# A change to a kernel

A Trainium2 kernel in raw Bass. Each change is traced through the code before it is run; then its result is given, and at the end why.

## The inputs

From the reference program:

~~~python
kernel_name = 'mk_conv_preact_d1_conv_nchw128_r4_14a504'
_drawn_inputs = setup_inputs
def setup_inputs(seed: int=0):
    np.random.seed(seed)
    _w = jnp.asarray
    def _rec_inputs():
        import jax
        import jax.numpy as jnp
        _gk = jax.random.key(seed)
        x = -0.0003957 + 1 * jax.random.normal(jax.random.fold_in(_gk, 1), (32, 32, 56, 56), jnp.float32)
        return x
    x = _rec_inputs()
    def _L0_conv_setup():
        import jax, jax.numpy as jnp
        import numpy as np
        DILATED_KS = (7, 7)
        SCALING = 1.0
        GROUPS = 1
        STRIDE = (1, 1)
        PADDING = (3, 3)
        def construct_kernel(weight, P):
            Hk, Wk = DILATED_KS
            lim_h, lim_w = (Hk // 2, Wk // 2)
            O, Cg, K = weight.shape
            ph = jnp.clip(P[0] * SCALING, -lim_h, lim_h) + lim_h
            pw = jnp.clip(P[1] * SCALING, -lim_w, lim_w) + lim_w
            ih = jnp.floor(ph).astype(jnp.int32)
            iw = jnp.floor(pw).astype(jnp.int32)
            rh = ph - ih
            rw = pw - iw
            cidx = jnp.broadcast_to(jnp.arange(Cg)[:, None], (Cg, K))
            kern = jnp.zeros((O, Cg, Hk, Wk), dtype=weight.dtype)
            corners = [(0, 0, (1 - rh) * (1 - rw)), (0, 1, (1 - rh) * rw), (1, 0, rh * (1 - rw)), (1, 1, rh * rw)]
            for di, dj, frac in corners:
                kern = kern.at[:, cidx, ih + di, iw + dj].add(weight * frac[None], mode='drop')
            return kern
        key = jax.random.key(seed)
        k1, k2, k3, k4 = jax.random.split(key, 4)
        x = jax.random.normal(k1, (32, 32, 56, 56), dtype=jnp.float32)
        weight = jax.random.normal(k2, (32, 32, 9), dtype=jnp.float32) * 0.05
        P = jax.random.normal(k3, (2, 32, 9), dtype=jnp.float32)
        bias = jax.random.normal(k4, (32,), dtype=jnp.float32) * 0.05
        return {'x': x, 'weight': weight, 'P': P, 'bias': bias}
    _L0_conv_all = _L0_conv_setup()
    _L0_conv_in = {k: v for k, v in _L0_conv_all.items() if k in ('weight', 'P', 'bias')}
    del _L0_conv_all
    return {'x': x, 'L0_conv_weight': _L0_conv_in['weight'], 'L0_conv_P': _L0_conv_in['P'], 'L0_conv_bias': _L0_conv_in['bias']}
def setup_inputs(seed=0):
    import zlib
    import numpy as np
    out = dict(_drawn_inputs(seed))
    spreads = {}
    factors = {}
    for name, (base, spread) in spreads.items():
        noise = np.random.default_rng([zlib.crc32(name.encode()), seed]).standard_normal(out[name].shape)
        drawn = base * np.exp(spread * noise) if base else spread * noise
        out[name] = jnp.asarray(drawn.astype(out[name].dtype))
    for name, factor in factors.items():
        out[name] = (out[name] * factor).astype(out[name].dtype)
    return out
~~~

## The kernel

This version passes the check below. Parts that the changes do not touch are left out, as marked.

~~~python
import concourse.bass as bass
from concourse import mybir
from contextlib import ExitStack
BATCH, CH, SIDE = 32, 32, 56
TAPS = 7
POINTS = 9
GROUPS = 4
ROWS = SIDE // GROUPS
PER = 2
UNITS = BATCH // PER
PLANE = ROWS * SIDE
PAD = TAPS // 2
WPAD = 64
QW = SIDE // 4
QS = QW + 1
N = PER * ROWS * QW
SLOTS = ROWS + 1
XLINES = PER * SLOTS
HALF = 64
X_SCALE = 256.0
W_SCALE = 2048.0
EPS = 1e-5
RING = 4
WINDOW = (2, 1, 0, 3)
STREAMS = [(1, 1), (1, 0), (1, 2), (0, 1), (0, 0), (0, 2), (2, 1), (2, 0), (2, 2)]
NS = len(STREAMS)
BATCHES = [(0, 1), (1, 2), (3, 1), (4, 2), (6, 1), (7, 2)]
THIRDS = 3
DIFFS = 4
NORMS = 2
OUTS = 7
NEWTON = 6
DMA = 16
LOAD = PER * GROUPS * DMA
SHIFTS = GROUPS * DMA
CHUNKS = 3
CP = CH * CHUNKS
def build(nc, x, weight, P, bias, out):
    fp32 = mybir.dt.float32
    fp16 = mybir.dt.float16
    i32 = mybir.dt.int32
    ALU = mybir.AluOpType
    ACT = mybir.ActivationFunctionType
    AX = mybir.AxisListType
    ctx = ExitStack()
    with ctx:
        def sb(name, shape, dt):
            return ctx.enter_context(nc.sbuf_tensor(name, shape, dt))
        def ps(name, shape):
            return ctx.enter_context(nc.psum_tensor(name, shape, fp32))
        def sem(name):
            return ctx.enter_context(nc.semaphore(name))
        xraw = sb("xraw", [128, RING * PER, PLANE], fp32)
        junk = sb("junk", [128, 2, PER, PLANE], fp16)
        moments = sb("moments", [128, 2 * PER], fp32)
        ssq = moments[:, 0:PER]
        xsum = moments[:, PER:2 * PER]
        negmean = sb("negmean", [128, PER], fp32)
        var = sb("var", [128, PER], fp32)
# ... lines 60 to 62 left out
        scale = sb("scale", [128, PER], fp32)
# ... lines 64 to 66 left out
        e = sb("e", [128, 3, 2, XLINES, QS], fp32)
        xs = sb("xs", [128, 2, NS, 2, SLOTS, QS, PER], fp16)
        xb = sb("xb", [128, 2, NS, 2, SLOTS, QS, PER], fp16)
        m11 = sb("m11", [128, N], fp32)
        eo = sb("eo", [128, N, 2], fp32)
        part = sb("part", [128, 2, N, 2], fp32)
        result = sb("result", [128, 2, PER * PLANE], fp32)
        wnat = sb("wnat", [CH, CH * POINTS], fp32)
        pts = sb("pts", [CP, 2, CHUNKS], fp32)
        offs = sb("offs", [CP, 24], fp32)
# ... lines 77 to 83 stand in the diff
        kern = sb("kern", [128, 4, 2, 2, HALF], fp32)
# ... lines 85 to 94 stand in the diff
        ps_x = ps("ps_x", [128, 2, 512])
        ps_y = ps("ps_y", [128, 2, 512])
        ps_s = ps("ps_s", [128, 512])
        ps_stat = ps("ps_stat", [128, 512])
# ... lines 99 to 109 stand in the diff
        folded = sem("folded")
        var_ready = sem("var_ready")
        std_ready = sem("std_ready")
# ... lines 113 to 116 left out
        hi_ready = sem("hi_ready")
        lo_ready = sem("lo_ready")
        conv_done = sem("conv_done")
        m11_ready = sem("m11_ready")
        seeded = sem("seeded")
# ... lines 122 to 131 stand in the diff
        edges_zeroed = sem("edges_zeroed")
        hats = sem("hats")
# ... lines 134 to 143 stand in the diff
        filt_summed = sem("filt_summed")
        whi_ready = sem("whi_ready")
        wlo_ready = sem("wlo_ready")
        marked = sem("marked")
        block = ctx.enter_context(nc.Block())
        def image(r, m):
            return xraw[:, r * PER + m, :]
# ... lines 151 to 169 stand in the diff
            return QS - 1 if STREAMS[s] in ((1, 1), (1, 2), (2, 1), (2, 2)) else QS
        def stream(s, par, count):
            i, j = STREAMS[s]
            if j != 1:
                return e[:, i].rearrange("p s (m n) q -> p s m (n q)", m=PER)
            src = xn[:, par, 0] if i == 1 else d[:, i // 2]
            return src[:, :, 1:2 * width(s):2].rearrange("p (m n) q -> p m n q", m=PER)
# ... lines 177 to 190 left out
        def two_phases(flat, k):
            return flat.rearrange("p (n k) -> p n k", k=4)[:, :, k::2]
        SUMS = [((1, 2), 0, 1), ((3, 4), 3, 3)]
        PURE = [(0, 4), (1, 7)]
        def filters(n):
            if n == 0:
                return sums4[:, 4:5], slice(0, 1)
# ... lines 198 to 209 stand in the diff
        def _(sp):
            def load(u, r, groups=range(GROUPS)):
                for m in range(PER):
                    for g in groups:
                        fetch(sp, u, r, m, g)
            def store(u, par):
                sp.wait_ge(combined, OUTS * u + OUTS)
                for m in range(PER):
# ... lines 218 to 223 stand in the diff
            load(2, 2)
            load(3, 3)
            with sp.Fori(0, UNITS // RING - 1) as it:
                for h in range(RING):
                    u = it * RING + h
                    sp.wait_ge(seeded, 2 * u + 2)
                    sp.wait_ge(last_group_normalised, NORMS * u + NORMS)
# ... lines 231 to 234 left out
            last_store(sp, 0)
            for par in range(2):
                sp.wait_ge(stored[par], LOAD * (UNITS // 2))
        @block.scalar
        def _(act):
            for m in range(PER):
# ... lines 241 to 252 stand in the diff
                act.wait_ge(negmean_ready, u + 1)
                if not isinstance(u, int) or u > 0:
                    act.wait_ge(folded, var_fold(u - 1))
                for m in range(PER):
                    last = act.activation(junk[:, r % 2, m, :], image(r, m), ACT.Square, bias=negmean[:, m:m + 1],
                                          accum_out=ssq[:, m:m + 1])
                last.then_inc(ssq_ready, 1)
            def root(u):
                act.wait_ge(var_ready, u + 1)
                act.activation(std[:, :], var[:, :], ACT.Sqrt).then_inc(std_ready, 1)
            def normalise(u, r, first=False):
                act.wait_ge(newton, NEWTON * (u + 1))
                if not first:
                    act.wait_ge(differenced, DIFFS * (u - 1))
                    act.wait_ge(hi_ready, NS * (u - 1))
                    act.wait_ge(lo_ready, NS * (u - 1))
                for m in range(PER):
                    act.activation(xn[0:96, r % 2, :, SLOTS * m + 1:SLOTS * m + 1 + ROWS, 1:1 + SIDE // 2],
                                   image(r, m)[0:96, :].rearrange("p (n w k) -> p k n w", n=ROWS, k=2),
                                   ACT.Identity, bias=offset[0:96, m:m + 1],
                                   scale=scale[0:96, m:m + 1]).then_inc(normalised, 1)
            def high(u, par, s, count, first=False):
                if s == 0:
                    act.wait_ge(normalised, NORMS * (u + 1))
                    act.wait_ge(last_group_normalised, NORMS * (u + 1))
                else:
                    act.wait_ge(differenced, DIFFS * u + {1: 1, 3: 2, 4: 3, 6: 2, 7: 4}[s])
                if not first:
                    act.wait_ge(conv_done, NS * (u - 2) + s + count)
                act.activation(halves(par, 0, s, count), stream(s, par, count), ACT.Copy).then_inc(hi_ready, count)
            def middle(u, first=False):
                act.wait_ge(conv_done, NS * u + 1)
                if not first:
                    act.wait_ge(combined, OUTS * (u - 1) + 1)
                act.activation(m11[:, :], bank(0), ACT.Identity, bias=biascol[:, 0:1],
# ... lines 288 to 346 stand in the diff
            for h in range(RING):
                u = UNITS - RING + h
                step(u, h, (u + 3) // RING, u + 1 < UNITS, u + 2 < UNITS, u + 3 < UNITS)
            last_store(act, 1)
        @block.vector
        def _(dve):
# ... lines 353 to 362 stand in the diff
                dve.reciprocal(rinv[:, :], std[:, :]).then_inc(newton, 1)
                dve.wait_ge(newton, k + 1)
                dve.tensor_tensor(rtmp[:, :], rinv[:, :], rinv[:, :], ALU.mult).then_inc(newton, 1)
                dve.wait_ge(newton, k + 2)
                dve.tensor_tensor(rtmp[:, :], rtmp[:, :], var[:, :], ALU.mult).then_inc(newton, 1)
                dve.wait_ge(newton, k + 3)
                dve.tensor_scalar(rtmp[:, :], rtmp[:, :], -0.5 * X_SCALE, 1.5 * X_SCALE,
                                  ALU.mult, ALU.add).then_inc(newton, 1)
# ... lines 371 to 374 left out
                dve.tensor_tensor(scale[:, :], rtmp[:, :], rinv[:, :], ALU.mult).then_inc(newton, 1)
                dve.wait_ge(newton, k + 5)
                dve.tensor_tensor(offset[:, :], scale[:, :], negmean[:, :], ALU.mult).then_inc(newton, 1)
            def less(o, x0, shift, x1):
                dve.tensor_tensor(o, both(x0, shift), both(x1, 0), ALU.subtract).then_inc(differenced, 1)
            def odd_differences(u, par):
                dve.wait_ge(normalised, NORMS * (u + 1))
                dve.wait_ge(last_group_normalised, NORMS * (u + 1))
                less(e[:, 1], xn[:, par, 0, :, 0:2 * QS:2], 2, xn[:, par, 0, :, 1:2 * QS:2])
            def differences(u, par):
                half = 2 * QS + 1
                dve.wait_ge(normalised, NORMS * (u + 1))
                dve.wait_ge(last_group_normalised, NORMS * (u + 1))
                even = xn[:, par, 1, :, 0:half]
                before = bass.AP(tensor=even.tensor, offset=even.offset - 1, ap=even.ap)
                less(d[:, :, :, 0:half], before, 1, xn[:, par, 0, :, 0:half])
            def second_differences(u, i):
                dve.wait_ge(differenced, DIFFS * u + 2)
                less(e[:, i], d[:, i // 2, :, 0:2 * QS:2], 2, d[:, i // 2, :, 1:2 * QS:2])
            def low(u, par, s, count):
                dve.wait_ge(hi_ready, NS * u + s + count)
                dve.tensor_tensor(halves(par, 1, s, count), stream(s, par, count), halves(par, 0, s, count),
                                  ALU.subtract).then_inc(lo_ready, count)
            def add(o, psum, x):
                dve.scalar_tensor_tensor(o, psum, scales[:, 1:2], x, ALU.mult, ALU.add).then_inc(combined, 1)
            def twice(ap):
                return ap.unsqueeze(2).broadcast_to([128, N, 2])
            def outs_0(u):
                dve.wait_ge(conv_done, NS * u + 3)
                dve.wait_ge(m11_ready, u + 1)
                add(eo[:, :, :], pair_of(ps_eo), twice(m11[:, :]))
            def outs_1(u):
                dve.wait_ge(conv_done, NS * u + 4)
                dve.wait_ge(combined, OUTS * u + 1)
                add(part[:, 0], twice(bank(3)), eo[:, :, :])
            def outs_2(u, par, nth):
                dve.wait_ge(conv_done, NS * u + 6)
                dve.wait_ge(combined, OUTS * u + 2)
                dve.wait_ge(stored[par], LOAD * nth)
                for m in range(PER):
                    add(two_phases(result[:, par, PLANE * m:PLANE * (m + 1)], 0), pair_of(ps_x)[:, m::PER],
                        part[:, 0, m::PER])
            def outs_3(u):
                dve.wait_ge(conv_done, NS * u + 7)
                dve.wait_ge(combined, OUTS * u + 1)
                add(part[:, 1], twice(bank(6)), eo[:, :, :])
            def outs_4(u, par):
                dve.wait_ge(conv_done, NS * u + 9)
                dve.wait_ge(combined, OUTS * u + 5)
                for m in range(PER):
                    add(two_phases(result[:, par, PLANE * m:PLANE * (m + 1)], 1), pair_of(ps_y)[:, m::PER],
                        part[:, 1, m::PER])
            def step(u, h, nth, nxt, stats, early):
# ... lines 428 to 454 left out
            dve.memset(zeros[:, :], 0.0).then_inc(zeros_built, 1)
# ... lines 456 to 458 left out
            dve.memset(ones[:, :], 1.0).then_inc(ones_built, 1)
            dve.memset(xn[:, :, :, :, 0:1], 0.0).then_inc(xn_zeroed, 1)
            dve.memset(xn[:, :, :, :, 1 + SIDE // 2:WPAD // 2], 0.0).then_inc(xn_zeroed, 1)
            for par in range(2):
                dve.memset(xn[:, par, :, ::SLOTS, 1:1 + SIDE // 2], 0.0).then_inc(xn_zeroed, 1)
                dve.memset(xn[96:128, par, :, ROWS::SLOTS, 1:1 + SIDE // 2], 0.0).then_inc(xn_zeroed, 1)
            dve.wait_ge(points_loaded, 2 * DMA)
# ... lines 466 to 468 left out
            for a, b, t in ((0, 16, 0), (16, 24, 1)):
                dve.scalar_tensor_tensor(hat[:, :, a:b], pts[:, t, :].unsqueeze(2).broadcast_to([CP, CHUNKS, b - a]),
                                         float(PAD), offs[:, a:b].unsqueeze(1).broadcast_to([CP, CHUNKS, b - a]),
                                         ALU.add, ALU.add).then_inc(hats, 1)
            dve.wait_ge(hats, 3)
            dve.scalar_tensor_tensor(hat[:, :, :], hat[:, :, :], -1.0, hat[:, :, :], ALU.mult, ALU.min
                                     ).then_inc(hats, 1)
            dve.wait_ge(hats, 4)
            dve.tensor_scalar(hat[:, :, :], hat[:, :, :], 1.0, 0.0, ALU.add, ALU.max).then_inc(hats, 1)
# ... lines 478 to 518 stand in the diff
                dve.wait_ge(whi_ready, n + 1)
                src, dst = filters(n)
                dve.tensor_tensor(flat(w[:, 1, dst]), flat(src), flat(w[:, 0, dst]), ALU.subtract
# ... lines 522 to 550 stand in the diff
            for h in range(4):
                u = UNITS - 4 + h
# ... lines 553 to 563 stand in the diff
            for n in range(8):
                j, q = n // 2, n % 2
                pool.memset(offs[:, 16 + n:17 + n], -float(4 * q + j)).then_inc(offs_built, 1)
            pool.memset(own[:, :], 0.0).then_inc(own_built, 1)
            for n in range(CHUNKS):
# ... lines 569 to 598 stand in the diff
                    pool.wait_ge(differenced, DIFFS * (u - 1))
                    pool.wait_ge(hi_ready, NS * (u - 1))
                    pool.wait_ge(lo_ready, NS * (u - 1))
                for m in range(PER):
                    pool.tensor_scalar(xn[96:128, u % 2, :, SLOTS * m:SLOTS * m + ROWS, 1:1 + SIDE // 2],
                                       image(u % RING, m)[96:128, :].rearrange("p (n w k) -> p k n w", n=ROWS, k=2),
                                       scale[96:128, m:m + 1], offset[96:128, m:m + 1], ALU.mult, ALU.add
                                       ).then_inc(last_group_normalised, 1)
# ... lines 607 to 638 stand in the diff
                pe.wait_ge(sum_ready, u + 1)
                pe.wait_ge(negmean_ready, u)
                fold_columns(PER, 2 * PER)
            def variance(u):
                pe.wait_ge(ssq_ready, u + 1)
                fold_columns(0, PER)
            def both_moments(u, mean_too=True):
                pe.wait_ge(ssq_ready, u + 1)
                pe.wait_ge(var_ready, u)
                if mean_too:
# ... lines 649 to 678 stand in the diff
                pe.wait_ge(lo_ready, NS * u + s + 1)
                into = bank(s).rearrange("p (n q) -> p n q", n=ROWS)
                order = [(n, q, t) for n in range(3) for q in range(2 if s < NS - 1 else 1) for t in range(2)]
                fresh = s not in (4, 5, 7, 8)
                for c, (n, q, t) in enumerate(order):
                    if n == 2 and order[c - 1][0] == 1:
                        pe.wait_ge(wlo_ready, FILTER_OF[s])
# ... lines 686 to 691 stand in the diff
                                         moving.rearrange("p n q m -> p n (q m)"),
# ... lines 693 to 699 stand in the diff
                    if s == 2 and not first:
# ... lines 701 to 709 stand in the diff
                    if s == 7:
# ... lines 711 to 717 stand in the diff
            for h in range(4):
                u = UNITS - 4 + h
                step(u, u % 2, u // 2, u + 2 < UNITS, u + 3 < UNITS)
# ... lines 721 to 734 left out
~~~

## The check

Each version is built for the chip and then run in the instruction-level simulator with its race detector on. The run must end, and the outputs must be finite and agree with the reference within bounds. A version can fail by a data race, a semaphore race, a deadlock, NaN or inf, wrong values, a read of memory that it has not written, or a refusal by the build. The simulator fills memory that was never written with NaN and refuses most reads of bytes that still belong to an earlier tile.

## Change 1, to the kernel above

~~~diff
--- before.py
+++ after.py
@@ -77,7 +77,6 @@
         hat = sb("hat", [CP, CHUNKS, 24], fp32)
         ident = sb("ident", [CH, CH], fp32)
         eye = sb("eye", [128, 128], fp32)
-        fold = sb("fold", [128, 128], fp32)
         own = sb("own", [CP, CH], fp32)
         diag = sb("diag", [CP, CHUNKS, 16, CH], fp32)
         cols = sb("cols", [CP, CHUNKS, 8, CH], fp32)
@@ -85,10 +84,11 @@
         sums4 = sb("sums4", [128, 5, 2, 2, HALF], fp32)
         w = sb("w", [128, 2, NS, 2, 2, HALF], fp16)
         wmax = sb("wmax", [CH, 1], fp32)
-        srow = sb("srow", [1, 5], fp32)
+        wmaxes = sb("wmaxes", [CH, 128], fp32)
+        power = sb("power", [128, 2], fp32)
         scales = sb("scales", [128, 3], fp32)
         biascol = sb("biascol", [128, 1], fp32)
-        ones = sb("ones", [1, 128], fp32)
+        ones = sb("ones", [CH, 128], fp32)
         unused = sb("unused", [1, 1], fp32)
         zeros = sb("zeros", [128, 512], fp16)
         ps_eo = ps("ps_eo", [128, 2, 512])
@@ -99,11 +99,13 @@
         var_ps = ps_stat[:, 0:PER]
         mean_ps = ps_stat[:, PER:2 * PER]
         x_loaded = [sem(f"x_loaded_{r}") for r in range(RING)]
+        first_image = sem("first_image")
         stored = [sem("stored_even"), sem("stored_odd")]
         weights_loaded = sem("weights_loaded")
         points_loaded = sem("points_loaded")
         bias_loaded = sem("bias_loaded")
         shifted = [[sem(f"shifted_{'even' if par == 0 else 'odd'}_{b}") for b in range(THIRDS)] for par in range(2)]
+        shifted_pure = [sem(f"shifted_pure_{b}") for b in range(THIRDS)]
         sum_ready = sem("sum_ready")
         negmean_ready = sem("negmean_ready")
         ssq_ready = sem("ssq_ready")
@@ -122,10 +124,8 @@
         combined = sem("combined")
         eye_built = sem("eye_built")
         own_built = sem("own_built")
-        fold_built = sem("fold_built")
         offs_built = sem("offs_built")
         ones_built = sem("ones_built")
-        ident_built = sem("ident_built")
         zeros_built = sem("zeros_built")
         xn_zeroed = sem("xn_zeroed")
         ends_zeroed = sem("ends_zeroed")
@@ -134,10 +134,11 @@
         diag_ready = sem("diag_ready")
         cols_ready = sem("cols_ready")
         weights_turned = sem("weights_turned")
+        ident_built = sem("ident_built")
         wmax_ready = sem("wmax_ready")
-        wmax_row = sem("wmax_row")
-        srow_step = sem("srow_step")
-        scales_in_psum = sem("scales_in_psum")
+        wmax_spread = sem("wmax_spread")
+        wmax_in_psum = sem("wmax_in_psum")
+        power_step = sem("power_step")
         scales_ready = sem("scales_ready")
         kern_in_psum = sem("kern_in_psum")
         kern_ready = sem("kern_ready")
@@ -151,19 +152,22 @@
         def dram_rows(t, u, m, g):
             return t[bass.ds(u * PER + m, 1), :, GROUPS - 1 - g::GROUPS, :].rearrange("m c n w -> (m c) n w")
         def fetch(queue, u, r, m, g):
+            early = isinstance(u, int) and u == 0 and m == 0
             queue.dma_start(image(r, m)[32 * g:32 * g + 32, :].rearrange("c (n w) -> c n w", w=SIDE),
-                            dram_rows(x, u, m, g)).then_inc(x_loaded[r], DMA)
+                            dram_rows(x, u, m, g)).then_inc(first_image if early else x_loaded[r], DMA)
+        def loaded(r, nth):
+            return LOAD * nth + (LOAD // PER if r == 0 else LOAD)
         def mean_fold(u):
-            return (1, 3)[u] if isinstance(u, int) and u < 2 else u + 2
+            return (1, 3, 5)[u] if isinstance(u, int) and u < 3 else u + 3
         def var_fold(u):
-            return 2 if isinstance(u, int) and u == 0 else u + 3
+            return (2, 4)[u] if isinstance(u, int) and u < 2 else u + 4
         def put(queue, u, par, m, g):
             queue.dma_start(dram_rows(out, u, m, g),
                             result[32 * g:32 * g + 32, par, PLANE * m:PLANE * (m + 1)].rearrange(
                                 "c (n w) -> c n w", w=SIDE)).then_inc(stored[par], DMA)
         def last_store(queue, first):
-            queue.wait_ge(combined, OUTS * UNITS)
             for m in range(PER):
+                queue.wait_ge(combined, OUTS * UNITS - 1 + m)
                 for g in (first, first + 2):
                     put(queue, UNITS - 1, (UNITS - 1) % 2, m, g)
         def width(s):
@@ -198,12 +202,12 @@
             if n == 1:
                 return sums4[:, 0:2], slice(1, 3)
             if n == 2:
+                return sums4[:, 2:4], slice(3, 7, 3)
+            if n == 3:
                 return kern[:, 0::2], slice(4, 6)
-            if n == 3:
-                return sums4[:, 2:4], slice(3, 7, 3)
             return kern[:, 1::2], slice(7, 9)
         FILTER_STEPS = 5
-        FILTER_OF = (1, 2, 2, 4, 3, 3, 4, 5, 5)
+        FILTER_OF = (1, 2, 2, 3, 4, 4, 3, 5, 5)
         def flat(ap):
             return ap.rearrange("p s a b c -> p s (a b c)")
         @block.sync
@@ -218,6 +222,7 @@
                     for g in range(GROUPS):
                         put(sp, u, par, m, g)
             load(0, 0, (0, 1))
+            sp.wait_ge(first_image, LOAD // PER)
             load(1, 1)
             sp.dma_start(biascol[:, :], bias.rearrange("(a c b) -> a c b", a=1, b=1)
                          .broadcast_to([GROUPS, CH, 1])).then_inc(bias_loaded, DMA)
@@ -241,12 +246,16 @@
                 for g in (2, 3):
                     fetch(act, 0, 0, m, g)
             act.wait_ge(ones_built, 1)
-            act.activation(unused[:, :], ones[:, 0:1], ACT.Sqrt)
+            act.activation(unused[:, :], ones[0:1, 0:1], ACT.Sqrt)
             def sums(u, r, nth):
-                act.wait_ge(x_loaded[r], LOAD * (nth + 1))
-                if not isinstance(u, int) or u > 0:
+                if isinstance(u, int) and u == 0:
+                    act.wait_ge(first_image, LOAD // PER)
+                else:
+                    act.wait_ge(x_loaded[r], loaded(r, nth))
                     act.wait_ge(folded, mean_fold(u - 1))
                 for m in range(PER):
+                    if m and isinstance(u, int) and u == 0:
+                        act.wait_ge(x_loaded[r], loaded(r, nth))
                     last = act.activation(junk[:, r % 2, m, :], image(r, m), ACT.Identity, accum_out=xsum[:, m:m + 1])
                 last.then_inc(sum_ready, 1)
             def squares(u, r):
@@ -288,59 +297,82 @@
                                scale=scales[:, 1:2]).then_inc(m11_ready, 1)
             def seed(u, r, k, first=False):
                 if first:
-                    act.wait_ge(marked, k + 1)
+                    act.wait_ge(marked, 1)
                 else:
                     act.wait_ge(combined, OUTS * (u - 1) + (4, 7)[k])
                 photo = xraw[:, PER * r:PER * (r + 1), :].rearrange("p m (n k) -> p m n k", k=4)[:, :, :, k::2]
                 act.activation(pair_of((ps_x, ps_y)[k]).rearrange("p (n m) k -> p m n k", m=PER), photo,
                                ACT.Copy, scale=scales[:, 2:3]).then_inc(seeded, 1)
-            def step(u, h, nth, nxt, stats, early, first=False, second=False):
+            def step(u, h, nth, nxt, stats, early):
                 a = 1 - h % 2
                 if nxt:
-                    high(u + 1, a, *BATCHES[0], first=first)
+                    high(u + 1, a, *BATCHES[0])
                 if stats:
                     squares(u + 2, (h + 2) % RING)
                 if nxt:
-                    high(u + 1, a, *BATCHES[1], first=first)
-                middle(u, first)
-                seed(u, h, 0, first)
+                    high(u + 1, a, *BATCHES[1])
+                middle(u)
+                seed(u, h, 0)
                 if early:
                     sums(u + 3, (h + 3) % RING, nth)
                 if nxt:
                     for batch in BATCHES[2:]:
-                        high(u + 1, a, *batch, first=first)
-                seed(u, h, 1, first)
+                        high(u + 1, a, *batch)
+                seed(u, h, 1)
                 if stats:
                     root(u + 2)
                     normalise(u + 2, (h + 2) % RING)
+            def take_filters(t):
+                act.wait_ge(kern_in_psum, 2 * t + 2)
+                act.wait_ge(scales_ready, 3)
+                act.activation(kern[:, :, :, t, :].rearrange("p j q (r o) -> p r (j q) o", r=2),
+                               (ps_eo, ps_x)[t][:, :, 0:256].rearrange("p r (v o) -> p r v o", o=CH),
+                               ACT.Copy, scale=scales[:, 0:1]).then_inc(kern_ready, 1)
+            def filter_high(n):
+                act.wait_ge(filt_summed, (2, 1, 3, 0, 0)[n])
+                act.wait_ge(kern_ready, 2)
+                src, dst = filters(n)
+                act.activation(flat(w[:, 0, dst]), flat(src), ACT.Copy).then_inc(whi_ready, 1)
             sums(0, 0, 0)
             squares(0, 0)
             root(0)
+            take_filters(0)
+            take_filters(1)
             act.wait_ge(xn_zeroed, 6)
             normalise(0, 0, first=True)
-            def filter_high(n):
-                act.wait_ge(filt_summed, (3, 1, 0, 2, 0)[n])
-                act.wait_ge(kern_ready, 2)
-                src, dst = filters(n)
-                act.activation(flat(w[:, 0, dst]), flat(src), ACT.Copy).then_inc(whi_ready, 1)
             act.wait_ge(edges_zeroed, 2)
             high(0, 0, *BATCHES[0], first=True)
             filter_high(0)
+            high(0, 0, *BATCHES[1], first=True)
             filter_high(1)
-            high(0, 0, *BATCHES[1], first=True)
             sums(1, 1, 0)
             filter_high(2)
+            high(0, 0, *BATCHES[2], first=True)
+            high(0, 0, *BATCHES[3], first=True)
+            act.wait_ge(bias_loaded, DMA)
+            middle(0, first=True)
             filter_high(3)
+            squares(1, 1)
+            seed(0, 0, 0, first=True)
+            high(0, 0, *BATCHES[4], first=True)
+            high(0, 0, *BATCHES[5], first=True)
             filter_high(4)
-            for batch in BATCHES[2:]:
-                high(0, 0, *batch, first=True)
-            squares(1, 1)
-            sums(2, 2, 0)
             root(1)
             normalise(1, 1, first=True)
-            act.wait_ge(bias_loaded, DMA)
-            for h in range(RING):
-                step(h, h, (h + 3) // RING, True, True, True, first=h == 0)
+            sums(2, 2, 0)
+            seed(0, 0, 1, first=True)
+            high(1, 1, *BATCHES[0], first=True)
+            high(1, 1, *BATCHES[1], first=True)
+            squares(2, 2)
+            high(1, 1, *BATCHES[2], first=True)
+            high(1, 1, *BATCHES[3], first=True)
+            sums(3, 3, 0)
+            high(1, 1, *BATCHES[4], first=True)
+            high(1, 1, *BATCHES[5], first=True)
+            root(2)
+            normalise(2, 2)
+            for h in range(1, RING):
+                step(h, h, (h + 3) // RING, True, True, True)
             with act.Fori(1, UNITS // RING - 1) as it:
                 for h in range(RING):
                     step(it * RING + h, h, it + (h + 3) // RING, True, True, True)
@@ -353,10 +385,12 @@
             def mean(u):
                 dve.wait_ge(folded, mean_fold(u))
                 dve.wait_ge(newton, NEWTON * u)
-                dve.tensor_copy(negmean[:, :], mean_ps).then_inc(negmean_ready, 1)
+                dve.tensor_scalar(negmean[:, :], mean_ps, -1.0 / (SIDE * SIDE), None, ALU.mult
+                                  ).then_inc(negmean_ready, 1)
             def spread(u):
                 dve.wait_ge(folded, var_fold(u))
-                dve.tensor_scalar(var[:, :], var_ps, -1.0, EPS, ALU.mult, ALU.add).then_inc(var_ready, 1)
+                dve.tensor_scalar(var[:, :], var_ps, 1.0 / (SIDE * SIDE), EPS, ALU.mult, ALU.add
+                                  ).then_inc(var_ready, 1)
             def rstd(u, first=False):
                 dve.wait_ge(std_ready, u + 1)
                 k = NEWTON * u
@@ -478,41 +512,37 @@
             dve.wait_ge(weights_loaded, DMA)
             dve.tensor_reduce(wmax[:, :], wnat[:, :], AX.X, ALU.max, apply_absolute_value=True
                               ).then_inc(wmax_ready, 1)
+            dve.wait_ge(wmax_ready, 1)
+            dve.tensor_scalar(wmaxes[:, :], ones[:, :], wmax[:, 0:1], None, ALU.mult).then_inc(wmax_spread, 1)
             dve.wait_ge(hats, 5)
             dve.wait_ge(own_built, 1 + CHUNKS)
             dve.wait_ge(weights_turned, 1)
             for k in range(CHUNKS):
+                if k == 2:
+                    mean(0)
                 dve.tensor_tensor(diag[:, k], hat[:, k, 0:16].unsqueeze(2).broadcast_to([CP, 16, CH]),
                                   own[:, :].unsqueeze(1).broadcast_to([CP, 16, CH]), ALU.mult
                                   ).then_inc(diag_ready, 1)
                 dve.tensor_tensor(cols[:, k], ps_s[0:CP, CH * k:CH * k + CH].unsqueeze(1).broadcast_to([CP, 8, CH]),
                                   hat[:, k, 16:24].unsqueeze(2).broadcast_to([CP, 8, CH]), ALU.mult
                                   ).then_inc(cols_ready, 1)
-            mean(0)
-            dve.wait_ge(wmax_row, 1)
-            dve.tensor_reduce(srow[:, 0:1], ps_stat[0:1, 8:8 + CH], AX.X, ALU.max).then_inc(srow_step, 1)
-            dve.wait_ge(srow_step, 1)
-            dve.tensor_scalar(srow[:, 1:2], srow[:, 0:1], 2.0 ** -60, None, ALU.max).then_inc(srow_step, 1)
-            dve.wait_ge(srow_step, 2)
-            dve.tensor_scalar(srow[:, 0:1].bitcast(i32), srow[:, 1:2].bitcast(i32), 0x7F800000, None,
-                              ALU.bitwise_and).then_inc(srow_step, 1)
-            dve.wait_ge(srow_step, 3)
-            dve.reciprocal(srow[:, 1:2], srow[:, 0:1]).then_inc(srow_step, 1)
-            dve.wait_ge(srow_step, 4)
-            dve.tensor_scalar(srow[:, 2:3], srow[:, 1:2], W_SCALE, None, ALU.mult).then_inc(srow_step, 1)
-            dve.tensor_scalar(srow[:, 3:4], srow[:, 0:1], 1.0 / (W_SCALE * X_SCALE), None,
-                              ALU.mult).then_inc(srow_step, 1)
-            dve.tensor_scalar(srow[:, 4:5], srow[:, 1:2], W_SCALE * X_SCALE, None, ALU.mult).then_inc(srow_step, 1)
-            dve.wait_ge(scales_in_psum, 1)
-            dve.tensor_copy(scales[:, :], ps_s[:, 128:131]).then_inc(scales_ready, 1)
-            dve.wait_ge(scales_ready, 1)
+            dve.wait_ge(wmax_in_psum, 1)
+            dve.tensor_reduce(power[:, 0:1], ps_y[:, 0, 0:CH], AX.X, ALU.max).then_inc(power_step, 1)
+            dve.wait_ge(power_step, 1)
+            dve.tensor_scalar(power[:, 1:2], power[:, 0:1], 2.0 ** -60, None, ALU.max).then_inc(power_step, 1)
+            dve.wait_ge(power_step, 2)
+            dve.tensor_scalar(power[:, 0:1].bitcast(i32), power[:, 1:2].bitcast(i32), 0x7F800000, None,
+                              ALU.bitwise_and).then_inc(power_step, 1)
+            dve.wait_ge(power_step, 3)
+            dve.reciprocal(power[:, 1:2], power[:, 0:1]).then_inc(power_step, 1)
+            dve.wait_ge(power_step, 4)
+            dve.tensor_scalar(scales[:, 0:1], power[:, 1:2], W_SCALE, None, ALU.mult).then_inc(scales_ready, 1)
+            dve.tensor_scalar(scales[:, 1:2], power[:, 0:1], 1.0 / (W_SCALE * X_SCALE), None,
+                              ALU.mult).then_inc(scales_ready, 1)
+            dve.tensor_scalar(scales[:, 2:3], power[:, 1:2], W_SCALE * X_SCALE, None, ALU.mult
+                              ).then_inc(scales_ready, 1)
             spread(0)
             rstd(0, first=True)
-            for t, pair in enumerate((ps_eo, ps_x)):
-                dve.wait_ge(kern_in_psum, 2 * t + 2)
-                dve.tensor_scalar(kern[:, :, :, t, :].rearrange("p j q (r o) -> p r (j q) o", r=2),
-                                  pair[:, :, 0:256].rearrange("p r (v o) -> p r v o", o=CH),
-                                  scales[:, 0:1], None, ALU.mult).then_inc(kern_ready, 1)
             def filter_sum(n, o, a, b):
                 dve.tensor_tensor(flat(o), flat(a), flat(b), ALU.add).then_inc(filt_summed, 1)
             def filter_low(n):
@@ -522,29 +552,47 @@
                                   ).then_inc(wlo_ready, 1)
             dve.wait_ge(kern_ready, 2)
             filter_sum(0, sums4[:, 0:2], kern[:, 0::2], kern[:, 1::2])
-            filter_sum(1, sums4[:, 2:4], kern[:, 0:2], kern[:, 2:4])
             dve.wait_ge(filt_summed, 1)
             filter_sum(2, sums4[:, 4:5], sums4[:, 0:1], sums4[:, 1:2])
+            filter_sum(1, sums4[:, 2:4], kern[:, 0:2], kern[:, 2:4])
             odd_differences(0, 0)
-            differences(0, 0)
             low(0, 0, *BATCHES[0])
             filter_low(0)
             low(0, 0, *BATCHES[1])
+            differences(0, 0)
+            mean(1)
+            second_differences(0, 0)
             filter_low(1)
-            second_differences(0, 0)
+            low(0, 0, *BATCHES[2])
             second_differences(0, 2)
-            mean(1)
-            for batch in BATCHES[2:4]:
-                low(0, 0, *batch)
-            for n in (2, 3, 4):
-                filter_low(n)
-            for batch in BATCHES[4:]:
-                low(0, 0, *batch)
+            low(0, 0, *BATCHES[3])
+            filter_low(2)
+            filter_low(3)
+            outs_0(0)
             spread(1)
+            low(0, 0, *BATCHES[4])
             rstd(1)
+            low(0, 0, *BATCHES[5])
+            filter_low(4)
+            outs_1(0)
+            odd_differences(1, 1)
+            low(1, 1, *BATCHES[0])
+            low(1, 1, *BATCHES[1])
             mean(2)
-            for u in range(2):
-                step(u, u, 0, True, True, True)
+            differences(1, 1)
+            outs_2(0, 0, 0)
+            second_differences(1, 0)
+            second_differences(1, 2)
+            low(1, 1, *BATCHES[2])
+            low(1, 1, *BATCHES[3])
+            outs_3(0)
+            outs_4(0, 0)
+            low(1, 1, *BATCHES[4])
+            low(1, 1, *BATCHES[5])
+            spread(2)
+            rstd(2)
+            mean(3)
+            step(1, 1, 0, True, True, True)
             with dve.Fori(1, UNITS // 2 - 2) as it:
                 for h in range(2):
                     step(it * 2 + h, h, it, True, True, True)
@@ -553,11 +601,12 @@
                 step(u, u % 2, u // 2, u + 1 < UNITS, u + 2 < UNITS, u + 3 < UNITS)
         @block.gpsimd
         def _(pool):
+            pool.dma_start(wnat[:, :], weight.rearrange("o c k -> o (c k)")).then_inc(weights_loaded, DMA)
             for t in range(2):
                 pool.dma_start(pts[:, t, :], P[t:t + 1].rearrange("t c (a k) -> (t c a) k", a=CHUNKS)
                                ).then_inc(points_loaded, DMA)
-            pool.dma_start(wnat[:, :], weight.rearrange("o c k -> o (c k)")).then_inc(weights_loaded, DMA)
             pool.memset(ident[:, :], 0.0).then_inc(ident_built, 1)
+            pool.memset(eye[:, :], 0.0).then_inc(eye_built, 1)
             pool.wait_ge(ident_built, 1)
             pool.affine_select(out=ident[:, :], in_=ident[:, :], compare_op=ALU.not_equal, fill=1.0,
                                base=0, pattern=[[-1, CH]], channel_multiplier=1).then_inc(ident_built, 1)
@@ -569,30 +618,29 @@
                 pool.wait_ge(own_built, n + 1)
                 pool.affine_select(out=own[:, :], in_=own[:, :], compare_op=ALU.not_equal, fill=1.0,
                                    base=-n, pattern=[[-CHUNKS, CH]], channel_multiplier=1).then_inc(own_built, 1)
-            pool.memset(eye[:, :], 0.0).then_inc(eye_built, 1)
             for n, k in enumerate(range(1 - GROUPS, GROUPS)):
+                cut = eye[:, 32 * max(k, 0):128 + 32 * min(k, 0)]
                 pool.wait_ge(eye_built, n + 1)
-                pool.affine_select(out=eye[:, :], in_=eye[:, :], compare_op=ALU.not_equal, fill=1.0,
-                                   base=32 * k, pattern=[[-1, 128]], channel_multiplier=1).then_inc(eye_built, 1)
-            pool.wait_ge(eye_built, 2 * GROUPS)
-            pool.tensor_scalar(fold[:, :], eye[:, :], -1.0 / (SIDE * SIDE), None, ALU.mult).then_inc(fold_built, 1)
+                pool.affine_select(out=cut, in_=cut, compare_op=ALU.not_equal, fill=1.0, base=32 * min(k, 0),
+                                   pattern=[[-1, 128 - 32 * abs(k)]], channel_multiplier=1).then_inc(eye_built, 1)
             for par in range(2):
                 pool.memset(xs[:, par, 0::6, :, :, QS - 1, :].rearrange("p s a n m -> p s (a n) m"), 0.0
                             ).then_inc(edges_zeroed, 1)
             for b in range(THIRDS):
-                pool.memset(xb[:, :, 3 * b + 2, 1, SLOTS - 1], 0.0).then_inc(ends_zeroed, 1)
-            def shift(u, par, b):
-                pool.wait_ge(hi_ready, NS * u + 3 * b + 3)
-                pool.wait_ge(lo_ready, NS * u + 3 * b + 3)
+                pool.memset(xb[:, :, 3 * b:3 * b + 3:2, 1, SLOTS - 1], 0.0).then_inc(ends_zeroed, 1)
+            def shift(u, par, b, first=0, count=3, landed=None):
+                pool.wait_ge(hi_ready, NS * u + 3 * b + first + count)
+                pool.wait_ge(lo_ready, NS * u + 3 * b + first + count)
                 line = QS * PER
-                run = 3 * 2 * SLOTS * line
-                src = xs[:, par, 3 * b:3 * b + 3].rearrange("p s a n q m -> p (s a n q m)")
-                dst = xb[:, par, 3 * b:3 * b + 3].rearrange("p s a n q m -> p (s a n q m)")
+                run = count * 2 * SLOTS * line
+                src = xs[:, par, 3 * b + first:3 * b + first + count].rearrange("p s a n q m -> p (s a n q m)")
+                dst = xb[:, par, 3 * b + first:3 * b + first + count].rearrange("p s a n q m -> p (s a n q m)")
                 for g in (0, 2, 1, 3):
                     past, k = divmod(WINDOW[g] + 2, GROUPS)
                     f = WINDOW.index(k)
                     pool.dma_start(dst[32 * g:32 * g + 32, 0:run - line * past],
-                                   src[32 * f:32 * f + 32, line * past:run]).then_inc(shifted[par][b], DMA)
+                                   src[32 * f:32 * f + 32, line * past:run]
+                                   ).then_inc(shifted[par][b] if landed is None else landed, DMA)
             def normalise(u):
                 pool.wait_ge(newton, NEWTON * (u + 1))
                 if u > 1:
@@ -607,32 +655,36 @@
             pool.wait_ge(ends_zeroed, THIRDS)
             pool.wait_ge(xn_zeroed, 6)
             normalise(0)
-            for u in range(UNITS):
+            for b in range(THIRDS):
+                shift(0, 0, b, 0, 1, shifted_pure[b])
+                if b == 2:
+                    normalise(1)
+                shift(0, 0, b, 1, 2)
+            for u in range(1, UNITS):
                 shift(u, u % 2, 0)
-                if u == 0:
-                    shift(u, u % 2, 1)
                 if u + 1 < UNITS:
                     normalise(u + 1)
-                if u:
-                    shift(u, u % 2, 1)
+                shift(u, u % 2, 1)
                 shift(u, u % 2, 2)
         @block.tensor
         def _(pe):
+            def mark(n):
+                return pe.matmul((ps_x, ps_y)[n // 2 % 2][:, n % 2, 0:N], zeros[:, 0:128], zeros[:, 0:N],
+                                 start=True, stop=True)
             pe.wait_ge(zeros_built, 1)
-            for n in range(8):
-                last = pe.matmul(ps_y[:, n % 2, 0:N], zeros[:, 0:128], zeros[:, 0:N], start=True, stop=True)
-            last.then_inc(marked, 1)
+            for n in range(20):
+                mark(n)
             pe.wait_ge(weights_loaded, DMA)
             pe.wait_ge(ident_built, 2)
             by_point = wnat[:, :].rearrange("o (p k) -> o k p", k=CHUNKS)
             for k in range(CHUNKS):
                 last = pe.matmul(ps_s[0:CP, CH * k:CH * k + CH], by_point[:, k], ident[:, :], start=True, stop=True)
             last.then_inc(weights_turned, 1)
-            pe.wait_ge(wmax_ready, 1)
-            pe.matmul(ps_stat[0:1, 8:8 + CH], wmax[:, :], ident[:, :], start=True, stop=True).then_inc(wmax_row, 1)
+            pe.wait_ge(wmax_spread, 1)
+            pe.matmul(ps_y[:, 0, 0:CH], wmaxes[:, :], ident[:, :], start=True, stop=True).then_inc(wmax_in_psum, 1)
             def fold_columns(a, b):
                 for p in (0, HALF):
-                    last = pe.matmul(ps_stat[p:p + HALF, a:b], fold[:, p:p + HALF], moments[:, a:b],
+                    last = pe.matmul(ps_stat[p:p + HALF, a:b], eye[:, p:p + HALF], moments[:, a:b],
                                      start=True, stop=True)
                 last.then_inc(folded, 1)
             def mean(u):
@@ -649,30 +701,25 @@
                     pe.wait_ge(sum_ready, u + 2)
                     pe.wait_ge(negmean_ready, u + 1)
                 fold_columns(0, 2 * PER if mean_too else PER)
-            pe.wait_ge(ones_built, 1)
+            pe.wait_ge(eye_built, 2 * GROUPS)
             for k in range(CHUNKS):
                 pe.wait_ge(diag_ready, k + 1)
                 pe.wait_ge(cols_ready, k + 1)
-                if k == CHUNKS - 1:
-                    pe.wait_ge(fold_built, 1)
-                    pe.wait_ge(wmax_ready, 1)
-                    mean(0)
                 for n in range(4):
                     last = pe.matmul((ps_eo, ps_x)[n // 2][:, n % 2, 0:256],
                                      diag[:, k, 4 * n:4 * n + 4, :].rearrange("p g c -> p (g c)"),
                                      cols[:, k].rearrange("p v o -> p (v o)"), start=k == 0, stop=k == CHUNKS - 1)
                     if k == CHUNKS - 1:
                         last.then_inc(kern_in_psum, 1)
-            pe.wait_ge(srow_step, 7)
-            pe.matmul(ps_s[:, 128:131], ones[:, :], srow[:, 2:5], start=True, stop=True).then_inc(scales_in_psum, 1)
+                if k == 0:
+                    mean(0)
             variance(0)
             pe.wait_ge(kern_ready, 2)
-            pe.wait_ge(scales_ready, 1)
-            for k in range(2):
-                last = pe.matmul(ps_x[:, k, 0:N], zeros[:, 0:128], zeros[:, 0:N], start=True, stop=True)
+            pe.wait_ge(scales_ready, 3)
+            pe.wait_ge(hi_ready, 1)
+            for n in range(12):
+                last = mark(n)
             last.then_inc(marked, 1)
-            mean(1)
-            both_moments(1)
             def convolve(u, par, s, nth):
                 i, j = STREAMS[s]
                 pe.wait_ge(whi_ready, FILTER_OF[s])
@@ -686,6 +733,11 @@
                     wide = min(QW, width(s) - q)
                     for p, xs_or_xb in ((HALF, xs), (0, xb)):
                         if c == 0 and p == 0 and s % 3 == 0:
+                            if isinstance(u, int) and u == 0:
+                                pe.wait_ge(shifted_pure[s // 3], SHIFTS)
+                            else:
+                                pe.wait_ge(shifted[par][s // 3], SHIFTS * (nth + 1))
+                        if c == 0 and p == 0 and s % 3 == 1 and isinstance(u, int) and u == 0:
                             pe.wait_ge(shifted[par][s // 3], SHIFTS * (nth + 1))
                         moving = xs_or_xb[:, par, s, n % 2, t:t + ROWS, q:q + wide, :]
                         last = pe.matmul(into[p:p + HALF, :, 0:PER * wide], w[:, n // 2, s, q, t, :],
@@ -693,7 +745,7 @@
                                          start=fresh and c == 0, stop=c == len(order) - 1,
                                          skip_group_check=not fresh)
                 last.then_inc(conv_done, 1)
-            def step(u, par, nth, stats, early, first=False):
+            def step(u, par, nth, stats, early, first=False, second=False):
                 for s in range(NS):
                     if s == 0 and not first:
                         pe.wait_ge(combined, OUTS * (u - 1) + 2)
@@ -701,9 +753,17 @@
                         pe.wait_ge(combined, OUTS * (u - 1) + 5)
                     if s == 3:
                         pe.wait_ge(m11_ready, u + 1)
+                    if s == 1 and first:
+                        mean(1)
+                    if s == 1 and second:
+                        both_moments(2)
+                    if s == 4 and first:
+                        variance(1)
+                    if s == 7 and first:
+                        mean(2)
+                    if s == 4 and stats and not first:
+                        both_moments(u + 2, early)
                     if s == 4:
-                        if stats:
-                            both_moments(u + 2, early)
                         pe.wait_ge(seeded, 2 * u + 1)
                     if s == 6:
                         pe.wait_ge(combined, OUTS * u + 1)
@@ -711,7 +771,7 @@
                         pe.wait_ge(seeded, 2 * u + 2)
                     convolve(u, par, s, nth)
             for u in range(2):
-                step(u, u, 0, True, True, first=u == 0)
+                step(u, u, 0, True, True, first=u == 0, second=u == 1)
             with pe.Fori(1, UNITS // 2 - 2) as it:
                 for h in range(2):
                     step(it * 2 + h, h, it, True, True)
~~~

### Trace

1. The diff, hunk by hunk.
 - Buffers: `fold` and `srow` go; `wmaxes` and `power` come; `ones` becomes [CH, 128].
 - Semaphores: `first_image`, `shifted_pure`, `wmax_spread`, `wmax_in_psum` and `power_step` come; `fold_built`, `wmax_row`, `srow_step` and `scales_in_psum` go.
 - Helpers: `fetch`, `loaded`, `mean_fold`, `var_fold`, `last_store`, `filters`, `FILTER_OF`.
 - SP waits on `first_image` before `load(1, 1)`.
 - ACT: split wait in `sums`, kernel evacuation in `take_filters`, unit 0 of `step` unrolled.
 - DVE: scaling moved into `mean` and `spread`, power of two on 128 partitions, unit 0 unrolled.
 - Pool: smaller `affine_select` cuts, more ends zeroed, unit 0 shifts split.
 - PE: `mark`, `wmaxes` matmul, folds with `eye`, folds moved inside `step`.

2. Load counts. LOAD = 2*4*16 = 128. For u=0, m=0, SP brings groups 0 and 1 and ACT brings 2 and 3, so `first_image` reaches 64 = LOAD // PER. x_loaded[0] gets only m=1, also 64. `loaded(0, 0)` = 64 and `loaded(0, 1)` = 192. Slots 1 to 3 give 128 and 256. Loop loads have a register u, so `early` is False and they use x_loaded. Every wait is for a full total.

3. The `eye` bands. For k=2 the cut is columns 64:128 with base 0, so the fill falls where p = j - 64. For k=-2 it is columns 0:64 with base -64, where p - 64 = j. Both match the removed form `base=32 * k`. Increments are 1 + 7 = 8, and PE waits for 2 * GROUPS = 8. `eye` now sums; `mean` applies -1/3136 and `spread` +1/3136. Before, `fold` carried the minus sign and `spread` removed it with -1.0. The values agree.

4. Weight maximum. `wmaxes[c, p]` = wmax[c]; against `ident` the output [128, 32] holds wmax on every partition. K=32, output 32 columns in one bank, legal. Does DVE read `ones` before its memset completes? There is no `ones_built` wait on DVE. The read follows `dve.wait_ge(wmax_ready, 1)`, an increment of a later DVE instruction than the memset, and the queue is strict FIFO per the Trainium skill's PSUM page. By then the memset is over. The `power` steps wait 1, 2, 3, 4 in turn, and the three columns of `scales` give scales_ready 3.

5. PSUM reuse around it. DVE reads ps_y bank 0 for `power`; PE next writes ps_eo, ps_x and ps_stat. The 12 marks write ps_x and ps_y only after kern_ready 2 and scales_ready 3, so ACT has finished with ps_x and DVE with ps_y. `take_filters` reads ps_eo after kern_in_psum 2 while PE may write ps_x: other banks. Its shapes are [128, 2, 8, 32] on both sides, fp32, and ACT may read PSUM. The 12 marks cover both banks of ps_x and ps_y and set the written bits over 392 columns; both first seeds wait for `marked` 1, after the last of them. Later ACT writes leave those bits alone, so streams 4, 5, 7 and 8 accumulate on the seed.

6. Fold counter. PE order: mean(0)=1, variance(0)=2, step 0: mean(1)=3, variance(1)=4, mean(2)=5; step 1: both_moments(2)=6 at s=1, both_moments(3)=7 at s=4; step 2: both_moments(4)=8. `mean_fold` gives 1, 3, 5, 6, 7 for units 0 to 4; `var_fold` gives 2, 4, 6, 7, 8. These agree, as does a middle unit: both_moments(10) is fold 14 = var_fold(10).

7. Can PE write ps_stat while DVE reads it? mean(2) waits only for sum_ready 3 and negmean_ready 2, not var_ready. But ACT runs `sums(2, 2, 0)` after `root(1)`, which waits for var_ready 2, so spread(1) has read. variance(1) waits for ssq_ready 2, behind negmean_ready 2. mean(1) lies after convolution 0, whose data came through spread(0). both_moments(2) has var_ready 2 and negmean_ready 3. `moments` is overwritten only behind folded 3, 4, 5 and 6. No overlap is left.

8. Filters. Sum completion order is 0, 2, 1, so sums4[:,4] is at 2, sums4[:,0:2] at 1, sums4[:,2:4] at 3; `(2, 1, 3, 0, 0)` fits. Destinations 0; 1,2; 3,6; 4,5; 7,8 fit FILTER_OF (1,2,2,3,4,4,3,5,5).

9. Split shift. `past` for groups 0..3 is 1, 0, 0, 1. With count 1, the last line of stream 3b is not written for groups 0 and 3. Is it NaN? The memset `3 * b:3 * b + 3:2` zeroes it in streams 3b and 3b+2, and Pool waits for ends_zeroed 3. Pure shifts give 64 on `shifted_pure[b]`, the others 64 on `shifted[0][b]`; PE waits for the first at s%3==0 and the second at s%3==1. Unit 2 then waits for 128, right.

10. Hang check, unit 0. DVE mean(0) at k==2 needs fold 1, issued by PE after k=0. ACT `take_filters` needs scales, given before spread(0); variance(0) needs only ssq. Convolution 0 needs hi 1, lo 1, pure shift 0 and filter 1, all before DVE stops at mean(1). mean(1) needs sum_ready 2, which ACT gives after differenced 1. middle(0) needs conv_done 1. spread(1) needs fold 4, reached after convolution 3: m11 1, filter 3, lo 4, all earlier. rstd(1) needs ACT root(1), behind high through stream 8, which needs differenced 4, given. Pool normalise(1) needs lo 7 before it and newton 12; low(6) precedes rstd(1).

11. Hang check, unit 1. DVE odd_differences(1) needs both normalises, available. mean(2) needs fold 5 at s=7, behind convolution 6 with combined 1 and filter 3. ACT squares(2) then runs, then high(3) with differenced 6. outs_4(0) needs convolution 8: hi, lo 9, filter 5, seeded 2. spread(2) needs fold 6 at step 1, s=1: convolution 0 of unit 1 needs shift(1,1,0), which Pool issues before normalise(2), and sum_ready 4, after ACT high B3. rstd(2) follows ACT root(2). No cycle appears.

12. Single buffers `e` and `d`. odd_differences(1) overwrites e[:,1] after low(0, B5), which waited for hi_ready 9, so every ACT read is over. normalise(2) waits for differenced 4, hi 9 and lo 9 before writing xn parity 0. The waits in rstd at left-out lines are unseen; the order puts rstd(2) after odd_differences(1), which waited for normalised 4 and last_group 4.

13. Last store. UNITS=16: the m=0 put waits for 111, which is outs_4 with m=0 of unit 15; m=1 waits for 112. Each put reads only its own PLANE slice. Space: 512 + 20 bytes leave and 512 + 8 come, with `ones` unchanged per partition.

14. Weighing. No fault survives. The riskiest new access is the PE write of mean(2) to ps_stat beside DVE's spread(1) read; ACT's order of `root(1)` before `sums(2, 2, 0)` closes it. The DVE body of `step` is left out, a remaining doubt. The forecast is that the version passes.

Verdict before the run: it passes the check (chance of passing: 85 in 100).

### Result

The version passed the check. It also gave the right result on a Trainium2 chip.

## Why change 1 passed

A near version failed with a data race:

~~~text
RaceCondition: Single-core race (core 0)
WRITE(eye) without proper synchronization with prior op READ(eye) which is PE instruction #23, but this WRITE is only synchronized with PE instructions through #0.
Prior Instruction I-2387 :  PE Matmult out=[dt.float32@ps_s_set+64:[[512, 96], [1, 32]]] in=[dt.float32@eye_set:[[128, 32], [1, 32]], dt.float32@wnat_set+2:[[288, 32], [3, 96]]] start_tensor_calc=True stop_tensor_calc=True tile_size=(32, 128) tile_position=(0, 0)  update:S[weights_turned]++1
[cut]
~~~

From that version to this one:

~~~diff
--- before.py
+++ after.py
@@ -76,6 +76,6 @@
         offs = sb("offs", [CP, 24], fp32)
         hat = sb("hat", [CP, CHUNKS, 24], fp32)
+        ident = sb("ident", [CH, CH], fp32)
         eye = sb("eye", [128, 128], fp32)
-        ident = eye[0:CH, 0:CH]
         own = sb("own", [CP, CH], fp32)
         diag = sb("diag", [CP, CHUNKS, 16, CH], fp32)
@@ -135,4 +135,5 @@
         cols_ready = sem("cols_ready")
         weights_turned = sem("weights_turned")
+        ident_built = sem("ident_built")
         wmax_ready = sem("wmax_ready")
         wmax_spread = sem("wmax_spread")
@@ -605,10 +606,9 @@
                 pool.dma_start(pts[:, t, :], P[t:t + 1].rearrange("t c (a k) -> (t c a) k", a=CHUNKS)
                                ).then_inc(points_loaded, DMA)
+            pool.memset(ident[:, :], 0.0).then_inc(ident_built, 1)
             pool.memset(eye[:, :], 0.0).then_inc(eye_built, 1)
-            def diagonal(n, k):
-                pool.wait_ge(eye_built, n)
-                pool.affine_select(out=eye[:, :], in_=eye[:, :], compare_op=ALU.not_equal, fill=1.0,
-                                   base=32 * k, pattern=[[-1, 128]], channel_multiplier=1).then_inc(eye_built, 1)
-            diagonal(1, 0)
+            pool.wait_ge(ident_built, 1)
+            pool.affine_select(out=ident[:, :], in_=ident[:, :], compare_op=ALU.not_equal, fill=1.0,
+                               base=0, pattern=[[-1, CH]], channel_multiplier=1).then_inc(ident_built, 1)
             for n in range(8):
                 j, q = n // 2, n % 2
@@ -619,6 +619,9 @@
                 pool.affine_select(out=own[:, :], in_=own[:, :], compare_op=ALU.not_equal, fill=1.0,
                                    base=-n, pattern=[[-CHUNKS, CH]], channel_multiplier=1).then_inc(own_built, 1)
-            for n, k in enumerate((-3, -2, -1, 1, 2, 3)):
-                diagonal(n + 2, k)
+            for n, k in enumerate(range(1 - GROUPS, GROUPS)):
+                cut = eye[:, 32 * max(k, 0):128 + 32 * min(k, 0)]
+                pool.wait_ge(eye_built, n + 1)
+                pool.affine_select(out=cut, in_=cut, compare_op=ALU.not_equal, fill=1.0, base=32 * min(k, 0),
+                                   pattern=[[-1, 128 - 32 * abs(k)]], channel_multiplier=1).then_inc(eye_built, 1)
             for par in range(2):
                 pool.memset(xs[:, par, 0::6, :, :, QS - 1, :].rearrange("p s a n m -> p s (a n) m"), 0.0
@@ -673,11 +676,11 @@
                 mark(n)
             pe.wait_ge(weights_loaded, DMA)
-            pe.wait_ge(eye_built, 2)
+            pe.wait_ge(ident_built, 2)
             by_point = wnat[:, :].rearrange("o (p k) -> o k p", k=CHUNKS)
             for k in range(CHUNKS):
-                last = pe.matmul(ps_s[0:CP, CH * k:CH * k + CH], by_point[:, k], ident, start=True, stop=True)
+                last = pe.matmul(ps_s[0:CP, CH * k:CH * k + CH], by_point[:, k], ident[:, :], start=True, stop=True)
             last.then_inc(weights_turned, 1)
             pe.wait_ge(wmax_spread, 1)
-            pe.matmul(ps_y[:, 0, 0:CH], wmaxes[:, :], ident, start=True, stop=True).then_inc(wmax_in_psum, 1)
+            pe.matmul(ps_y[:, 0, 0:CH], wmaxes[:, :], ident[:, :], start=True, stop=True).then_inc(wmax_in_psum, 1)
             def fold_columns(a, b):
                 for p in (0, HALF):
~~~

The identity is the place where it could most easily have broken. PE turns the weights with `ident` early, while Pool is still building the banded `eye`. The version keeps two tensors. `ident = sb("ident", [CH, CH], fp32)` gets exactly two Pool writes, and `pe.wait_ge(ident_built, 2)` covers both. `eye` gets a memset and seven cuts, and its first PE read, in `mean(0)`, comes after `pe.wait_ge(eye_built, 2 * GROUPS)`, which is 8.

The near version made `ident = eye[0:CH, 0:CH]` and let PE go at `eye_built` 2. Six more `diagonal` calls then rewrote all of `eye` with no wait on PE. The message names a Matmult that reads `eye` with `wnat_set+2` and writes `ps_s_set+64`: the k = 2 turn. It is PE instruction #23, which fits 20 marks plus 3 turns. The write is only synchronized "through #0". Those six selects would leave the same values in the corner block, but the checker asks for an order, not for equal values. What the near version does on a chip is not run.

The rule comes from the message and the code: a write over bytes that another engine has read must be ordered after that read. The Trainium skill agrees that engines are ordered only by semaphores.

The trace in hindsight. The forecast was right. Step 3 decided the `eye` side: 1 + 7 = 8 increments against a wait for 8. The trace never asked who else writes the bytes of `ident`; step 4 merely used it, so the near version's hazard was closed only in part. The closing choice of `ps_stat` as riskiest is sound in its order (`root(1)` before `sums(2, 2, 0)`) but is not where the near version broke. One sentence of step 7 is false: it says `moments` is overwritten only behind folded 3, 4, 5 and 6, but `sums(1, 1, 0)` overwrites `xsum` behind folded 1 (`mean_fold(0)`) and `squares(1, 1)` overwrites `ssq` behind folded 2 (`var_fold(0)`). Those waits cover the folds that read the old values, so its conclusion stands. Step 12 noted unseen lines in `rstd`, and step 14 the left-out DVE body of `step`; the pass in the simulator settles both for the check, and the chip's right result supports them there.

To carry over. When a small constant such as an identity is made a slice of a larger tensor that another engine is still building, check every later write to the whole tensor against the early reader. A wait on a partial build count orders the earlier writes only.
